# A change to a kernel

A Trainium2 kernel in raw Bass. Each change is traced through the code before it is run; then its result is given, and at the end why.

## The inputs

The reference program's inputs, by name, type and shape:

~~~text
L0_attn_u: float32 [4, 1024, 256]
L0_attn_log_neg_real: float32 [64]
L0_attn_imag: float32 [64]
L0_attn_B_mat: float32 [64, 256]
L0_attn_C_mat: float32 [256, 64]
L0_attn_D: float32 [256]
L0_attn_gamma: float32 [256]
L0_attn_beta: float32 [256]
L0_ffn_gate_w: float32 [64, 256]
L0_ffn_gate_bias: float32 [64]
L0_ffn_eg_w: float32 [64, 128, 256]
L0_ffn_eu_w: float32 [64, 128, 256]
L0_ffn_ed_w: float32 [64, 256, 128]
L0_ffn_sg_w: float32 [256, 256]
L0_ffn_su_w: float32 [256, 256]
L0_ffn_sd_w: float32 [256, 256]
L1_attn_Wq: float32 [256, 1024]
L1_attn_bq: float32 [1024]
L1_attn_Wk: float32 [256, 1024]
L1_attn_bk: float32 [1024]
L1_attn_Wv: float32 [256, 1024]
L1_attn_bv: float32 [1024]
L1_attn_Wo: float32 [1024, 256]
L1_attn_bo: float32 [256]
L1_ffn_w_gate: int32 [768, 256]
L1_ffn_w_up: int32 [768, 256]
L1_ffn_w_down: int32 [256, 768]
~~~

## The kernel

This version passes the check below. Parts that the changes do not touch are left out, as marked.

~~~python
import math
from contextlib import ExitStack
import concourse.bass as bass
from concourse import mybir
ALU = mybir.AluOpType
ACT = mybir.ActivationFunctionType
AX = mybir.AxisListType
F32 = mybir.dt.float32
BF16 = mybir.dt.bfloat16
I32 = mybir.dt.int32
P = 128
BATCH, SEQ, D = 4, 1024, 256
# ... lines 13 to 23 left out
STREAM = 32
FILLS, ZERO_ROW = 16, 4 * ROW
H, C = 16, 64
HC = H * C
# ... lines 28 to 35 left out
def view(ap, dims, offset=0):
    return bass.AP(tensor=ap.tensor, offset=ap.offset + offset, ap=[list(ap.ap[0])] + [list(d) for d in dims])
def wait(eng, sem, value):
    if isinstance(value, int) and value <= 0:
        return
    eng.wait_ge(sem, value)
# ... lines 42 to 45 left out
        self.eng, self.sem, self.n = eng, sem, 0
# ... lines 47 to 61 left out
    def sem(self, name):
        return self.ctx.enter_context(self.nc.semaphore(f"{self.tag}_{name}"))
# ... lines 64 to 67 left out
    k.before = a.sb("before", [P, P])
# ... lines 69 to 106 left out
def normalise_and_route(nc, k, io, scratch):
    with ExitStack() as ctx:
# ... lines 109 to 120 left out
        bank = [a.ps(f"bank{i}") for i in range(8)]
# ... lines 122 to 127 left out
        turned, evacuated, logit_done, score_done, zeroed = (
            a.sem(s) for s in ("turned", "evac", "logit", "score", "zeroed"))
# ... lines 130 to 138 left out
        with nc.Block(no_gpsimd_drain=True) as block:
            @block.sync
            def _(sp):
# ... lines 142 to 150 left out
                for q in range(FILLS):
                    sp.dma_start(fill[q].rearrange("p (r n) -> p r n", n=ZERO_ROW),
                                 view(k.zeros[:], [[0, SLOTS * ROW // (FILLS * P * ZERO_ROW)], [1, ZERO_ROW]])
# ... lines 154 to 167 left out
            def _(pool):
# ... lines 169 to 174 left out
                nc.gpsimd.memset(view(keep[:], [[E, HALF_TILES]]), 0.0).then_inc(masks, 1)
# ... lines 176 to 187 left out
            def _(act):
                lag = QUARTER + 2
                for n in range(NT + 3):
                    if n < NT:
                        act.wait_ge(turned, n + 1)
                        nc.scalar.copy(k.xnT[:, n], turn[n % 4]).then_inc(evacuated, 1)
# ... lines 194 to 198 left out
            def _(pe):
# ... lines 200 to 207 left out
                for n in range(NT + 2):
                    if n < NT:
# ... lines 210 to 213 left out
                        ins.then_inc(turned, 1)
# ... lines 215 to 228 left out
            def _(dve):
# ... lines 230 to 243 left out
                def select(h):
# ... lines 245 to 247 left out
                    c(v.tensor_tensor(sc, sc, view(gate_bias[:], [[0, HALF_TILES], [1, E]]), ALU.add))
                    c(v.tensor_reduce(gm[:], sc.rearrange("p n (g e) -> p n g e", g=GROUPS), AX.X, ALU.max))
                    other = view(gm[:], [[GROUPS, HALF_TILES], [0, GROUPS], [1, GROUPS]])
                    own = view(gm[:], [[GROUPS, HALF_TILES], [1, GROUPS], [0, GROUPS]])
                    a4 = view(cmpa[:], [[E, HALF_TILES], [GROUPS, GROUPS], [1, GROUPS]])
                    b4 = view(cmpb[:], [[E, HALF_TILES], [GROUPS, GROUPS], [1, GROUPS]])
                    c.mark(v.tensor_tensor(a4, other, own, ALU.is_gt))
                    c(v.tensor_tensor(b4, other, own, ALU.is_equal))
                    c(v.tensor_tensor(b4, b4, view(k.tri8[:], [[0, HALF_TILES], [GROUPS, GROUPS], [1, GROUPS]]), ALU.mult))
                    c(v.tensor_tensor(cmpa[:], cmpa[:], cmpb[:], ALU.add))
                    c(v.tensor_reduce(rank[:], a4, AX.X, ALU.add))
                    c(v.scalar_tensor_tensor(out=view(ms, [[EG, HALF_TILES * GROUPS], [1, EG]]),
                                             in0=view(rank[:], [[1, HALF_TILES * GROUPS], [0, EG]]), scalar=float(TOPG),
                                             in1=view(sc, [[EG, HALF_TILES * GROUPS], [1, EG]]),
# ... lines 262 to 265 left out
                    thr = view(top8[:, halves(h), :], [[8, HALF_TILES], [0, E]], TOPK - 1)
                    gt, eq, cb = (view(x[:], [[E, HALF_TILES], [1, E]]) for x in (cmpa, cmpb, cmpc))
# ... lines 268 to 273 left out
                    c(v.tensor_tensor(cb, cb, view(small[:], [[1, HALF_TILES], [0, E]]), ALU.is_le))
# ... lines 275 to 296 left out
                for q in range(4):
                    dve.wait_ge(cum_done, q + 1)
                    v.tensor_tensor(key[:, tiles(q), :], cum[q], view(base[:], [[0, QUARTER], [1, E]]), ALU.add
# ... lines 300 to 324 left out
                c(v.memset(view(fresh[:], [[STREAM, SLOT_BLOCKS // STREAM]]), 1.0))
# ... lines 326 to 329 left out
def fetch_weights(k, io, sp, i, j):
    at = i + j * STREAM
    rows = io["experts"].rearrange("(e p) d -> p e d", p=P)
    fetch = sp.value_load(k.fetch[0:1, at:at + 1], min_val=0, max_val=2 * E - 1)
    sp.dma_start(k.w[j][:].unsqueeze(1), rows[:, bass.ds(fetch // 2, 1), :], cond=fetch % 2).then_inc(k.w_in[j], 16)
def recurrence_and_shared(nc, k, io, scratch):
    with ExitStack() as ctx:
# ... lines 337 to 360 left out
        HALF = SEQ // 512
        pair = lambda x, p: x[:, 2 * p:2 * p + 2, :].rearrange("p n d -> p (n d)")
        with nc.Block(no_gpsimd_drain=True) as block:
# ... lines 364 to 369 left out
            def _(act):
# ... lines 371 to 386 left out
                for b in range(BATCH):
                    if b < BATCH - 1:
                        silu(2 * b + 2)
                    for p in range(4 * b, 4 * b + 4):
                        act.wait_ge(y_done, p + 1)
                        nc.scalar.copy(pair(xs, p), y[p % 2][:]).then_inc(u_done, 1)
# ... lines 393 to 556 left out
def routed_experts(nc, k, io, scratch):
    RING, HALF_RING = SLOT_BLOCKS // STREAM, SLOT_BLOCKS // STREAM // 2
    TURNS = STREAM
    with ExitStack() as ctx:
# ... lines 561 to 575 left out
        turned, xT_ready, gu_done, gate_ready, hid_ready, y_done, y_ready = (
            a.sem(s) for s in ("turned", "xT", "gu", "gate", "hid", "y_done", "y_ready"))
# ... lines 578 to 589 left out
        with nc.Block(no_gpsimd_drain=True) as block:
# ... lines 591 to 611 left out
            def _(pe):
                def turn(j, i):
# ... lines 614 to 617 left out
                    ins.then_inc(turned, 1)
# ... lines 619 to 632 left out
                def blocks(i):
                    begun = not (isinstance(i, int) and i == 0)
                    for j in range(RING):
# ... lines 636 to 638 left out
                        elif begun:
# ... lines 640 to 642 left out
                        elif begun:
# ... lines 644 to 649 left out
            def _(act):
                def keep(i, j):
                    act.wait_ge(y_done, done(i, j))
                    wait(act, y_out[j], i * 16)
                    nc.scalar.copy(yo[j][:], yp[j % 2][:]).then_inc(y_ready, 1)
                def blocks(i):
                    for j in range(RING):
# ... lines 657 to 661 left out
                        elif not (isinstance(i, int) and i == 0):
# ... lines 663 to 669 left out
            def _(dve):
                def find(i, u, h, step):
                    part, n = slice(h * HALF_RING, (h + 1) * HALF_RING), i * 2 + h
                    if step == 0:
# ... lines 674 to 676 left out
                        nc.vector.tensor_tensor(hit[:, part, :], xr[:, part, D:D + TOPK],
                                                view(own[:, 0, part], [[1, HALF_RING], [0, TOPK]]), ALU.is_equal
                                                ).then_inc(hit_done, 1)
                    elif step == 1:
# ... lines 681 to 683 left out
                    elif step == 2:
# ... lines 685 to 695 left out
                def choose(n, step):
# ... lines 697 to 701 left out
                    elif step == 1:
# ... lines 703 to 708 left out
                def add_states(n, step):
# ... lines 710 to 715 left out
                    elif step == 1:
# ... lines 717 to 727 left out
                def turn(i, u):
                    for j in range(RING):
                        dve.wait_ge(turned, done(i, j))
# ... lines 731 to 734 left out
                        elif not (isinstance(i, int) and i == 0):
# ... lines 736 to 756 left out
                c(nc.vector.tensor_tensor(k.choice_w[:], k.choice_w[:], view(weight_sum[:], [[0, TOPK], [1, NT]]), ALU.mult))
            @block.sync
            def _(sp):
                x_rows = scratch["slot_x"].rearrange("(b p) d -> p b d", p=P)
                def load_x(i, j):
                    wait(sp, turned, done(i, j) - RING)
# ... lines 763 to 784 left out
def combine(nc, k, io, scratch):
    with ExitStack() as ctx:
# ... lines 787 to 798 left out
        first_done, diag_ready, acc_done, summed, moments, pow_done, xn_done, turned, evacuated = (
            a.sem(s) for s in ("first", "diag", "acc", "summed", "moments", "pow", "xn", "turned", "evac"))
# ... lines 801 to 804 left out
        with nc.Block(no_gpsimd_drain=True) as block:
# ... lines 806 to 814 left out
            def _(dve):
# ... lines 816 to 822 left out
                def weights(step):
# ... lines 824 to 829 left out
                    elif step == 1:
# ... lines 831 to 836 left out
                    elif step == 2:
                        c(v.tensor_copy(parts[64:128, :], rest[64:128, :]))
                    elif step == 3:
                        c(v.tensor_tensor(rest[64:128, :], rest[64:128, :], parts[64:128, :], ALU.subtract))
                    elif step == 4:
# ... lines 842 to 851 left out
                def normalise(g):
# ... lines 853 to 858 left out
                    v.tensor_tensor(k.x[:, members(g), :], k.x[:, members(g), :],
                                    view(bo[:], [[0, GROUP], [1, D]]), ALU.add).then_inc(x2_done, 1)
# ... lines 861 to 880 left out
            def _(pe):
                for n in range(NT + AFTER):
# ... lines 883 to 890 left out
                    if n >= AFTER:
# ... lines 892 to 896 left out
                        ins.then_inc(turned, 1)
            @block.scalar
            def _(act):
# ... lines 900 to 907 left out
                for n in range(NT + AFTER):
                    if n + 2 < NT:
                        weigh(n + 2)
                    if n >= AFTER:
                        i = n - AFTER
                        act.wait_ge(turned, i + 1)
                        wait(act, xT_out[i % TURN_RING], 16 * (i // TURN_RING))
                        nc.scalar.copy(xT[:, i % TURN_RING], tr[i % 2][:]).then_inc(evacuated, 1)
                        act.wait_ge(evacuated, i + 1)
                        act.dma_start(scratch["xT"][i], xT[:, i % TURN_RING].rearrange("p c t -> p (c t)")
                                      ).then_inc(xT_out[i % TURN_RING], 16)
            @block.sync
            def _(sp):
                picked = scratch["picked"][0:T * TOPK, :].rearrange("(n p j) d -> n p (j d)", p=P, j=TOPK)
                def load(n):
                    wait(sp, summed, n - RING + 1)
                    sp.dma_start(y[n % RING][:].rearrange("p j d -> p (j d)"), picked[n]).then_inc(y_in[n % RING], 16)
                def store(g):
                    sp.wait_ge(x2_done, g + 1)
                    sp.dma_start(tokens(scratch["x2"])[:, members(g), :], k.x[:, members(g), :]).then_inc(x2_out, 16)
                for n in range(RING):
                    load(n)
                sp.dma_start(bo[:], io["bo"].partition_broadcast(P)).then_inc(bo_in, 16)
                for i, name in enumerate(("WqT", "WkT", "WvT")):
                    sp.dma_start(k.wqkv[i][:], io[name].rearrange("(c p) n -> p c n", p=P)).then_inc(w_in, 16)
                for i, name in enumerate(("bq", "bk", "bv")):
                    sp.dma_start(rest[:, i * HC:(i + 1) * HC], io[name].partition_broadcast(P)).then_inc(w_in, 16)
                sp.dma_start(k.wo[:], io["Wo"].rearrange("(c p) n -> p c n", p=P)).then_inc(w_in, 16)
                for i, (name, c) in enumerate((("wgT", DC), ("wuT", DC), ("wdT", HT))):
                    sp.dma_start(stage[i][:].rearrange("p (c n) -> p c n", c=c),
                                 io[name].rearrange("(c p) n -> p c n", p=P)).then_inc(w_in, 16)
                for n in range(RING, NT):
                    load(n)
                    if n % GROUP == 0 and n >= 3 * GROUP:
                        store(n // GROUP - 3)
                for g in range(NT // GROUP - 3, NT // GROUP):
                    store(g)
                sp.wait_ge(evacuated, NT)
                sp.dma_start(scratch["xT"][NT], xT[:, TURN_RING - 1].rearrange("p c t -> p (c t)")
                             ).then_inc(xT_out[TURN_RING - 1], 16)
                sp.wait_ge(x2_out, 16 * NT // GROUP)
                for j in range(TURN_RING):
                    sp.wait_ge(xT_out[j], 16 * (NT // TURN_RING + (j == TURN_RING - 1)))
RANGE = C // 2
HALF = RANGE * H
BLK = 8
NB = RANGE // BLK
ROWS = 4
FRONT = (ROWS - 1) * H
QL = FRONT + HALF
FULL, TAIL = ROWS * HALF, 64
LEAST = 65
HU = H // 2
NTRI = 2 * NB
TRI_ORDER = ((0, 7, 2, 5, 4, 3, 6, 1), (0, 1, 2, 3, 4, 7, 6, 5))
NCH = 3 * NTRI
S_RING, PV_RING = 6, 4
NUP = HT // 2
USES = {"U0": 1, "K0": 2, "K1": 3, "V1": 4, "U1": 5, "U2": 6, "Q0": 7, "V0": 8, "Q1": 9}
NWORK = len(USES)
LAG = 3
FIRST, BODY = 2, 10
def attention_and_ffn(nc, k, io, scratch):
    with ExitStack() as ctx:
        a = Alloc(nc, ctx, "at")
        wqkv, bias, part_rows, wo, wgT, wuT, wdT = k.wqkv, k.bias, k.part_rows, k.wo, k.wgT, k.wuT, k.wdT
        keep_max, keep_min = k.keep_max, k.keep_min
        s_slot = [a.sb(f"s{i}", [P, FULL + TAIL]) for i in range(S_RING)]
        pv_slot = [a.sb(f"pv{i}", [P, FULL + TAIL]) for i in range(PV_RING)]
        q = [a.sb(f"q{i}", [P, QL]) for i in range(2)]
        m = [a.sb(f"m{i}", [P, QL]) for i in range(2)]
        k_near, vv, fall = (a.sb(s, [P, HALF]) for s in ("k_near", "v", "fall"))
        k_far = [a.sb(f"k_far{u}", [P, HALF]) for u in range(2)]
        k_low, k_top = (a.sb(s, [P, H * C]) for s in ("k_low", "k_top"))
        xT = [a.sb(f"xT{i}", [P, DC, P]) for i in range(2)]
        x2 = a.sb("x2", [P, D])
        log_den, inv = (a.sb(s, [P, NB * P]) for s in ("log_den", "inv"))
        inv2 = log_den
        attnT = a.sb("attnT", [P, HC // P, P])
        gu_sb = a.sb("gu_sb", [P, NUP, 2, 2, P])
        hid = a.sb("hid", [P, NUP, 2, P])
        out_sb = a.sb("out_sb", [P, D])
        num, den = [a.ps(f"num{i}") for i in range(2)], [a.ps(f"den{i}") for i in range(2)]
        kp, vp = a.ps("kp"), a.ps("vp")
        work, misc = a.ps("work"), a.ps("misc")
# ... lines 993 to 1000 stand in the diff
            a.sem(s) for s in ("num_done", "den_done", "log_done", "inv_ready", "newton"))
        silu_done, hid_done, acc_done, y_ready, settled, zeroed = (
            a.sem(s) for s in ("silu", "hid", "acc", "y_ready", "settled", "zeroed"))
        def tile_loop(eng, tile):
            for t in range(FIRST):
                tile(t, t % 2)
            with eng.Fori(0, (NT - FIRST) // BODY) as i:
                for j in range(BODY):
                    tile(i * BODY + (FIRST + j), j % 2)
        def first(t):
            return isinstance(t, int) and t == 0
        def count(t, c):
            return t * NCH + (c + 1)
        def work_use(t, name):
            return t * NWORK + (5 + USES[name])
        def is_rect(c):
            return NTRI <= c < 2 * NTRI
        def unit_of(c):
            return 0 if c < NTRI else 1
        def triangle(c):
            start = TRI_ORDER[unit_of(c)][c % NTRI] * ROWS
            return start, (RANGE - start) * H
        def slot(ring, c):
            return ring[c % len(ring)]
        def part(ring, c):
            n = HALF if is_rect(c) else triangle(c)[1]
            return view(slot(ring, c)[:], [[n, ROWS], [1, n]], FULL - ROWS * n)
        def by_row(ap):
            return bass.AP(tensor=ap.tensor, offset=ap.offset, ap=[ap.ap[0], ap.ap[1], [H, RANGE], [1, H]])
        def by_query(x, c):
            if is_rect(c):
                return view(x, [[0, ROWS], [1, HALF]], FRONT)
            return view(x, [[-H, ROWS], [1, triangle(c)[1]]], FRONT)
        def by_key(x, c):
            if is_rect(c):
                return view(x, [[H, ROWS], [0, RANGE], [1, H]], (c - NTRI) * ROWS * H)
            start, n = triangle(c)
            return view(x, [[0, ROWS], [1, n]], start * H)
        def multiply(out, other, keys, c):
            if is_rect(c):
                return nc.vector.tensor_tensor(by_row(out), by_row(other), keys, ALU.mult)
            return nc.vector.tensor_tensor(out, other, keys, ALU.mult)
        with nc.Block() as block:
            @block.sync
            def _(sp):
                def load(t, u):
                    if not isinstance(t, int) or t >= 2:
                        sp.wait_ge(work_done, work_use(t - 2, "U2"))
                        settle(sp, settled)
                    sp.dma_start(xT[u][:].rearrange("p c t -> p (c t)"),
                                 scratch["xT"][bass.ds(t, 1)].rearrange("o p n -> (o p) n")).then_inc(xT_in[u], 16)
                def finish(t):
                    wait(sp, y_ready, t)
                    settle(sp, settled)
                    sp.dma_start(x2[:], tokens(scratch["x2"])[:, bass.ds(t, 1), :].rearrange("p o d -> p (o d)")
                                 ).then_inc(x2_in, 16)
                    sp.wait_ge(y_ready, t + 1)
                    settle(sp, settled)
                    sp.dma_start(tokens(io["out"])[:, bass.ds(t, 1), :].rearrange("p o d -> p (o d)"), out_sb[:]
                                 ).then_inc(y_out, 16)
                def tile(t, u):
                    load(t + 1, 1 - u)
                    if not first(t):
                        finish(t - 1)
                load(0, 0)
                tile_loop(sp, tile)
                finish(NT - 1)
# ... lines 1068 to 1103 stand in the diff
                    nc.gpsimd.memset(q[h][:, 0:FRONT], 0.0).then_inc(padded, 1)
# ... lines 1105 to 1112 stand in the diff
            def _(act):
                def keep_k(t, u, half, source=work):
                    act.wait_ge(scanned, t * 4 + (half * 2 + 2))
                    wait(act, kp_ready, t * 2 - 1)
                    for low, dst in ((0, k_near), (RANGE, k_far[u])):
                        ins = nc.scalar.copy(view(dst[:], [[H, RANGE], [1, HU]], half * HU),
                                             view(source[:], [[-1, RANGE], [C, HU]], low + RANGE - 1))
                    ins.then_inc(k_out, 1)
                def keep_q(t, h, use, source=work):
                    n = t * 2 + h
# ... lines 1123 to 1132 stand in the diff
                    wait(act, vp_ready, n)
                    nc.scalar.copy(vv[:], source[:]).then_inc(v_out, 1)
                def keep_up(t, r, use):
                    act.wait_ge(work_done, use)
                    wait(act, hid_done, t)
                    nc.scalar.copy(gu_sb[:, r].rearrange("p s h t -> p (s h t)"), work[:]).then_inc(up_out, 1)
                def show_k(t, u, h):
                    act.wait_ge(k_out, t * 2 + 2)
                    wait(act, mult_done, t * NCH + h * 2 * NTRI)
                    nc.scalar.copy(kp[:], (k_far[u] if h else k_near)[:]).then_inc(kp_ready, 1)
                def show_v(t, h):
                    act.wait_ge(v_out, t * 2 + (h + 1))
                    wait(act, pv_done, t * NCH + h * 2 * NTRI)
                    nc.scalar.copy(vp[:], vv[:]).then_inc(vp_ready, 1)
                def reciprocal(t, h):
                    n = t * 2 + h
                    act.wait_ge(den_done, count(t, NCH - 1 if h else NTRI - 1))
                    wait(act, newton, n * 3)
                    nc.scalar.activation(log_den[:], den[h][:], ACT.Ln).then_inc(log_done, 1)
                    act.wait_ge(log_done, n + 1)
                    nc.scalar.activation(inv[:], log_den[:], ACT.Exp, scale=-1.0).then_inc(inv_ready, 1)
                def silu(t):
                    act.wait_ge(up_out, t * NUP + NUP)
                    wait(act, acc_done, t)
                    nc.scalar.activation(hid[:], gu_sb[:, :, 0], ACT.Silu).then_inc(silu_done, 1)
                SHOW_V, SHOW_K_FAR, SHOW_K_NEXT = {1: 0, 17: 1}, 13, 21
                KEEP_Q1, KEEP_V1, KEEP_Q0, KEEP_V0 = 0, 13, 19, 22
                SUMS_PAST, SUMS_HERE = 2, 14
                KEEP_UP, SILU = {4: 0, 15: 1, 17: 2}, 18
                KEEP_K = {8: 0, 12: 1}
                def tile(t, u):
                    for c in range(NCH):
                        act.wait_ge(sub_done, count(t, c))
                        nc.scalar.activation(part(s_slot, c), part(s_slot, c), ACT.Exp, scale=C ** -0.5
                                             ).then_inc(exp_done, 1)
                        if c in SHOW_V:
                            show_v(t, SHOW_V[c])
                        if c == KEEP_Q1:
                            keep_q(t, 1, t * NWORK + 5)
                        if c == SUMS_PAST and not first(t):
                            reciprocal(t - 1, 1)
                        if c == SUMS_HERE:
                            reciprocal(t, 0)
                        if c == KEEP_V1:
                            keep_v(t * 2 + 1, work_use(t, "V1"))
                        if c in KEEP_UP:
                            r = KEEP_UP[c]
                            keep_up(t, r, work_use(t, f"U{r}"))
                        if c == SILU:
                            silu(t)
                        if c in KEEP_K:
                            keep_k(t + 1, 1 - u, KEEP_K[c])
                        if c == KEEP_Q0:
                            keep_q(t + 1, 0, work_use(t, "Q0"))
                        if c == KEEP_V0:
                            keep_v(t * 2 + 2, work_use(t, "V0"))
                        if c == SHOW_K_FAR:
                            show_k(t, u, 1)
                        if c == SHOW_K_NEXT:
                            show_k(t + 1, 1 - u, 0)
                keep_k(0, 0, 0)
                keep_k(0, 0, 1, source=first_k)
                keep_q(0, 0, 3, source=first_q)
                keep_v(0, 4, source=first_v)
                show_k(0, 0, 0)
                tile_loop(act, tile)
                reciprocal(NT - 1, 1)
            @block.vector
            def _(dve):
                v = nc.vector
                def products(t, c):
                    if c in (0, NTRI):
                        dve.wait_ge(q_out, t * 2 + (1 + unit_of(c)))
                    if c in (0, 2 * NTRI):
                        dve.wait_ge(kp_ready, t * 2 + (1 + c // (2 * NTRI)))
                    wait(dve, den_done, count(t, c - S_RING))
                    wait(dve, pv_done, count(t, c - S_RING))
                    multiply(part(s_slot, c), by_query(q[unit_of(c)][:], c), by_key(kp[:], c), c).then_inc(mult_done, 1)
                def times_v(t, c):
                    dve.wait_ge(exp_done, count(t, c))
                    if c in (0, 2 * NTRI):
                        dve.wait_ge(vp_ready, t * 2 + (1 + c // (2 * NTRI)))
                    wait(dve, num_done, count(t, c - PV_RING))
                    multiply(part(pv_slot, c), part(s_slot, c), by_key(vp[:], c), c).then_inc(pv_done, 1)
                def scan(t, half, step, use, source=work):
                    flat = lambda x: x[:].rearrange("p h c -> p (h c)")
# ... lines 1219 to 1230 stand in the diff
                        dve.wait_ge(inv_ready, n + 1)
                        v.tensor_tensor(den[h][:], den[h][:], inv[:], ALU.mult).then_inc(newton, 1)
                    elif step == 1:
                        dve.wait_ge(newton, n * 3 + 1)
                        v.scalar_tensor_tensor(out=inv2[:], in0=den[h][:], scalar=2.0, in1=inv[:],
                                               op0=ALU.subtract, op1=ALU.mult).then_inc(newton, 1)
                    else:
                        dve.wait_ge(newton, n * 3 + 2)
                        dve.wait_ge(num_done, count(t, NCH - 1 if h else NTRI - 1))
                        wait(dve, acc_done, t)
                        v.scalar_tensor_tensor(out=attnT[:, NB * h:NB * h + NB, :].rearrange("p c t -> p (c t)"),
                                               in0=num[h][:], scalar=-1.0, in1=inv2[:], op0=ALU.mult, op1=ALU.mult
                                               ).then_inc(newton, 1)
                def output(t):
                    dve.wait_ge(acc_done, t + 1)
                    dve.wait_ge(x2_in, 16 * (t + 1))
                    wait(dve, y_out, 16 * t)
                    v.tensor_tensor(out_sb[:], misc[:, 0:D], x2[:], ALU.add).then_inc(y_ready, 1)
                SCAN = {8: (0, 0), 9: (0, 1), 12: (1, 0), 13: (1, 1)}
# ... lines 1250 to 1255 stand in the diff
                            products(t, c)
                        if AHEAD <= c < BACK:
                            products(t, c + 1)
                        if c >= LAG:
                            times_v(t, c - LAG)
                        elif not first(t):
                            times_v(t - 1, NCH + c - LAG)
# ... lines 1263 to 1268 stand in the diff
                            divide(t, 0, DIVIDE_HERE[c])
                        if c == OUTPUT and not first(t):
                            output(t - 1)
# ... lines 1272 to 1277 stand in the diff
                    times_v(NT - 1, c)
                for step in range(3):
                    divide(NT - 1, 1, step)
                output(NT - 1)
            @block.tensor
            def _(pe):
                def project(t, u, which, half, into=work):
                    pe.wait_ge(xT_in[u], 8 * (t - u) + 16)
                    cols = slice(half * HALF, half * HALF + HALF)
                    for c in range(DC):
                        nc.tensor.matmul(into[:], xT[u][:, c, :], wqkv[which][:, c, cols], start=(c == 0), stop=False)
                    nc.tensor.matmul(into[:], part_rows[:], bias[:, which, cols], start=False, stop=True
                                     ).then_inc(work_done, 1)
                def up(u, r):
                    for s, w in ((0, wgT), (1, wuT)):
                        for h in range(2):
                            tile = 2 * r + h
                            for c in range(DC):
                                ins = nc.tensor.matmul(work[:, (2 * s + h) * P:(2 * s + h + 1) * P],
                                                       w[:, c, tile * P:(tile + 1) * P], xT[u][:, c, :],
                                                       start=(c == 0), stop=(c == DC - 1))
                    ins.then_inc(work_done, 1)
                def sum_rows(dst, ring, c):
                    buf, n = slot(ring, c), HALF if is_rect(c) else triangle(c)[1]
                    for x in range(ROWS):
                        late = 0 if is_rect(c) else x * H
                        for b in range(math.ceil((n - late) / P)):
                            at = FULL - (ROWS - x) * n + late + b * P
                            wide = max(LEAST, min(P, n - late - b * P))
                            ins = nc.tensor.matmul(dst[0:wide, b * P:(b + 1) * P], buf[:, at:at + wide], k.ident[:],
                                                   start=(c in (0, NTRI) and x == 0 and b == 0), stop=False,
                                                   is_transpose=True, skip_group_check=True)
                    return ins
                def sum_den(t, c):
                    h = unit_of(c)
                    if c in (0, NTRI):
                        wait(pe, newton, t * 6 + (3 * h - 4))
                    pe.wait_ge(exp_done, count(t, c))
                    sum_rows(den[h], s_slot, c).then_inc(den_done, 1)
                def sum_num(t, c):
                    h = unit_of(c)
                    if c in (0, NTRI):
                        wait(pe, newton, t * 6 + (3 * h - 3))
                    pe.wait_ge(pv_done, count(t, c))
                    sum_rows(num[h], pv_slot, c).then_inc(num_done, 1)
                def down(t, step):
                    if step == 0:
                        pe.wait_ge(hid_done, t + 1)
                        wait(pe, y_ready, t)
                    if step < 3:
                        for i in (2 * step, 2 * step + 1):
                            nc.tensor.matmul(misc[:, 0:D], hid[:, i // 2, i % 2, :], wdT[:, i, :], start=(i == 0),
                                             stop=False)
                        return
                    if step in (3, 5):
                        pe.wait_ge(newton, t * 6 + (3 if step == 3 else 6))
                    for i in (2 * step - 6, 2 * step - 5):
                        ins = nc.tensor.matmul(misc[:, 0:D], attnT[:, i, :], wo[:, i, :], start=False,
                                               stop=(i == HC // P - 1))
                    if step == 6:
                        ins.then_inc(acc_done, 1)
                DOWN_HERE, DOWN_PAST = {20: 0, 21: 1, 22: 2, 23: 3}, {2: 4, 5: 5, 8: 6}
                def prepare(t, u, c):
                    if c == 2:
                        pe.wait_ge(q_out, t * 2 + 2)
                        up(u, 0)
                    elif c == 4:
                        pe.wait_ge(up_out, t * NUP + 1)
                        project(t + 1, 1 - u, 1, 0)
                    elif c == 8:
                        pe.wait_ge(k_out, t * 2 + 3)
                        project(t + 1, 1 - u, 1, 1)
                    elif c == 12:
                        pe.wait_ge(k_out, t * 2 + 4)
                        project(t, u, 2, 1)
                    elif c == 14:
                        pe.wait_ge(v_out, t * 2 + 2)
                        up(u, 1)
                    elif c == 15:
                        pe.wait_ge(up_out, t * NUP + 2)
                        up(u, 2)
                    elif c == 17:
                        pe.wait_ge(up_out, t * NUP + 3)
# ... lines 1361 to 1366 stand in the diff
                        project(t + 1, 1 - u, 0, 1)
                def tile(t, u):
                    for c in range(NCH):
                        sum_den(t, c)
                        prepare(t, u, c)
                        if c:
                            sum_num(t, c - 1)
                        elif not first(t):
                            sum_num(t - 1, NCH - 1)
                        if c in DOWN_PAST and not first(t):
                            down(t - 1, DOWN_PAST[c])
                        if c in DOWN_HERE:
                            down(t, DOWN_HERE[c])
                project(0, 0, 1, 0)
                project(0, 0, 1, 1, into=first_k)
                project(0, 0, 0, 0, into=first_q)
                project(0, 0, 2, 0, into=first_v)
                pe.wait_ge(k_out, 1)
# ... lines 1385 to 1390 stand in the diff
                sum_num(NT - 1, NCH - 1)
                for step in range(4, 7):
                    down(NT - 1, step)
class Shared:
    pass
def lay_out_shared(k, a):
    first = {"xnT": (NT, D), "bT": (DC, P), "cT": (D,), "sgT": (DC, NSH * P), "suT": (DC, NSH * P), "sdT": (NSH, D),
             "gamma": (D,), "beta": (D,), "zeros": (ZERO_ROW,), "bu": (2, SEQ)}
    last = {"wq": (DC, HC), "wk": (DC, HC), "wv": (DC, HC), "wo": (HC // P, D), "wgT": (DC, HID), "wuT": (DC, HID),
            "wdT": (HT, D), "keep_max": (H // 2, C), "keep_min": (H // 2, C)}
    sizes = lambda table: sum(math.prod(shape) for shape in table.values())
    region = a.sb("region", [P, max(sizes(first), sizes(last))])
    def carve(table):
        parts, at = [], 0
        for shape in table.values():
            part = region[:, at:at + math.prod(shape)]
            at += math.prod(shape)
            parts.append(part.rearrange("p (a b) -> p a b", a=shape[0]) if len(shape) == 2 else part)
        return parts
    k.xnT, k.bT, k.cT, k.sgT, k.suT, k.sdT, k.gamma, k.beta, k.zeros, k.bu = carve(first)
    k.xs, k.xnT = k.xnT, k.xnT.rearrange("p n (c t) -> p n c t", c=DC)
    wq, wk, wv, k.wo, k.wgT, k.wuT, k.wdT, k.keep_max, k.keep_min = carve(last)
    k.wqkv = [wq, wk, wv]
    k.bias, k.part_rows = a.sb("bias", [P, 3, HC], BF16), a.sb("part_rows", [P, P], BF16)
def build(nc, io, scratch):
    k = Shared()
    with ExitStack() as outer:
        a = Alloc(nc, outer, "k")
        make_constants(nc, a, k)
        lay_out_shared(k, a)
        with ExitStack() as early:
            b = Alloc(nc, early, "e")
            k.x, k.xn = b.sb("x", [P, NT, D]), b.sb("xn", [P, NT, ROW])
            k.slot = b.sb("slot", [P, NT, 8], I32)
            k.choice_w = b.sb("choice_w", [P, TOPK, NT])
            k.fetch = b.sb("fetch", [P, SLOT_BLOCKS], I32)
            k.vec, k.skip = b.sb("vec", [P, 2]), b.sb("skip", [P, DC])
            k.slots_filled, k.scattered, k.ssm_in = b.sem("slots_filled"), b.sem("scattered"), b.sem("ssm_in")
            with ExitStack() as chosen:
                d = Alloc(nc, chosen, "c")
                k.comb, k.key, k.top8 = d.sb("comb", [P, NT, E]), d.sb("key", [P, NT, E]), d.sb("top8", [P, NT, 8])
                normalise_and_route(nc, k, io, scratch)
                k.mv, k.rstd = d.sb("mv", [P, NT, 2]), d.sb("rstd", [P, NT])
                k.w = [d.sb(f"w{j}", [P, 3 * D]) for j in range(STREAMS)]
                k.w_in = [d.sem(f"w_in{j}") for j in range(STREAMS)]
                recurrence_and_shared(nc, k, io, scratch)
                routed_experts(nc, k, io, scratch)
            combine(nc, k, io, scratch)
        attention_and_ffn(nc, k, io, scratch)
def kernel(**inputs):
    import numpy as np
    import concourse.bacc as bacc
    from concourse.bass_utils import run_bass_kernel_spmd
    g = {n: np.asarray(v) for n, v in inputs.items()}
    f0, f1, s0, a1 = "L0_ffn_", "L1_ffn_", "L0_attn_", "L1_attn_"
    def halves(w):
        return w.reshape(E, INTER, DC, P).transpose(0, 3, 2, 1).reshape(E * P, DC * INTER)
    def by_channel(w):
        return w.reshape(-1, H, 2, C // 2)[..., ::-1].transpose(0, 2, 3, 1).reshape(w.shape)
    arrays = {
        "u": g[s0 + "u"].reshape(T, D),
        "log_neg_real": g[s0 + "log_neg_real"].reshape(NS, 1), "imag": g[s0 + "imag"].reshape(NS, 1),
        "bT": g[s0 + "B_mat"].T, "cT": g[s0 + "C_mat"].T,
        "D": g[s0 + "D"].reshape(DC, P).T, "gamma": g[s0 + "gamma"], "beta": g[s0 + "beta"],
        "gate_wT": g[f0 + "gate_w"].T, "gate_bias": g[f0 + "gate_bias"],
        "experts": np.concatenate([halves(g[f0 + "eg_w"]), halves(g[f0 + "eu_w"]),
                                   g[f0 + "ed_w"].transpose(0, 2, 1).reshape(E * P, D)], axis=1),
        "sgT": g[f0 + "sg_w"].T, "suT": g[f0 + "su_w"].T, "sdT": g[f0 + "sd_w"].T,
        "WqT": by_channel(g[a1 + "Wq"]), "WkT": g[a1 + "Wk"], "WvT": by_channel(g[a1 + "Wv"]),
        "Wo": by_channel(g[a1 + "Wo"].T).T,
        "bq": by_channel(g[a1 + "bq"]), "bk": g[a1 + "bk"], "bv": by_channel(g[a1 + "bv"]),
        "bo": g[a1 + "bo"],
        "wgT": g[f1 + "w_gate"].T, "wuT": g[f1 + "w_up"].T, "wdT": g[f1 + "w_down"].T,
    }
    arrays = {n: np.ascontiguousarray(v) for n, v in arrays.items()}
    nc = bacc.Bacc("TRN2", target_bir_lowering=False, num_devices=1)
    io = {n: nc.dram_tensor(n, v.shape, mybir.dt.from_np(v.dtype), kind="ExternalInput").ap()
          for n, v in arrays.items()}
    io["out"] = nc.dram_tensor("out", (T, D), F32, kind="ExternalOutput").ap()
    scratch = {n: nc.dram_tensor(n, shape, F32).ap() for n, shape in (
# ... lines 1471 to 1475 left out
~~~

## The check

Each version is built for the chip and then run in the instruction-level simulator with its race detector on. The run must end, and the outputs must be finite and agree with the reference within bounds. A version can fail by a data race, a semaphore race, a deadlock, NaN or inf, wrong values, a read of memory that it has not written, or a refusal by the build. The simulator fills memory that was never written with NaN and refuses most reads of bytes that still belong to an earlier tile. The race detector takes semaphore waits and drains, with what follows from them, as order. Queue order serves between TensorE's matmuls and transposes, except in the row-tile case below; on another engine it does not order a compute instruction's write after an earlier compute instruction's read, whatever the distance. It also counts as data races, when nothing orders them, two engines on one PSUM bank and 32-partition quadrant, reads included; two matmuls from different row tiles of one tiling mode into one bank and quadrant; and two Pool instructions in which different Q7 cores both read or both write the same 16 partitions, the cores being counted from each operand's start partition. A wait on an engine's compute instruction covers its earlier compute instructions. Most reads of SBUF or PSUM bytes last written under another tensor's name are refused, padding included.

## Change 1, to the kernel above

~~~diff
--- before.py
+++ after.py
@@ -993,8 +993,9 @@
         first_k, first_q, first_v = num[0], num[1], den[1]
         x2_in, y_out, padded = (a.sem(s) for s in ("x2_in", "y_out", "padded"))
         xT_in = [a.sem(f"xT_in{u}") for u in range(2)]
-        work_done, k_out, q_out, v_out, up_out, scanned, max_step = (
-            a.sem(s) for s in ("work_done", "k_out", "q_out", "v_out", "up_out", "scanned", "max_step"))
+        work_done, k_out, q_out, v_out, up_out, scanned, max_step, max0_step = (
+            a.sem(s) for s in ("work_done", "k_out", "q_out", "v_out", "up_out", "scanned", "max_step",
+                              "max0_step"))
         kp_ready, vp_ready, mult_done, sub_done, exp_done, pv_done = (
             a.sem(s) for s in ("kp", "vp", "mult", "sub", "exp", "pv"))
         num_done, den_done, log_done, inv_ready, newton = (
@@ -1068,36 +1069,36 @@
                 sp.wait_ge(y_out, 16 * NT)
             @block.gpsimd
             def _(pool):
-                def maxima(t, h, step):
-                    n = t * 2 + h
+                def maxima(t, step):
+                    h = 1
                     turned = lambda x: view(x[:], [[-1, RANGE], [C, H]], h * RANGE + RANGE - 1)
                     rows = lambda x, at=0: view(x[:], [[H, RANGE], [1, H]], at)
                     if step == 0:
                         pool.wait_ge(scanned, t * 4 + 4)
-                        pool.wait_ge(q_out, n + 1)
+                        pool.wait_ge(q_out, t * 2 + 2)
                         nc.gpsimd.tensor_tensor(rows(m[h], FRONT), turned(k_top), rows(m[h], FRONT), ALU.mult).then_inc(max_step, 1)
                     elif step == 1:
                         nc.gpsimd.tensor_tensor(rows(fall), turned(k_low), rows(fall), ALU.mult).then_inc(max_step, 1)
                     else:
-                        pool.wait_ge(max_step, n * 3 + 2)
+                        pool.wait_ge(max_step, t * 3 + 2)
                         nc.gpsimd.tensor_tensor(m[h][:, FRONT:QL], m[h][:, FRONT:QL], fall[:], ALU.subtract
                                                 ).then_inc(max_step, 1)
                 def gated(t):
                     pool.wait_ge(silu_done, t + 1)
                     nc.gpsimd.tensor_tensor(hid[:], hid[:], gu_sb[:, :, 1], ALU.mult).then_inc(hid_done, 1)
-                MAXIMA_HERE, MAXIMA_NEXT = {3: 0, 4: 1, 5: 2}, {21: 0, 22: 1, 23: 2}
+                MAXIMA_HERE = {3: 0, 4: 1, 5: 2}
                 GATED = 20
                 def tile(t, u):
                     for c in range(NCH):
-                        if c in (0, NTRI):
-                            pool.wait_ge(max_step, t * 6 + (3 + 3 * unit_of(c)))
+                        if c == 0:
+                            pool.wait_ge(max0_step, t * 3 + 3)
+                        if c == NTRI:
+                            pool.wait_ge(max_step, t * 3 + 3)
                         pool.wait_ge(mult_done, count(t, c))
                         nc.gpsimd.tensor_tensor(part(s_slot, c), part(s_slot, c), by_query(m[unit_of(c)][:], c),
                                                 ALU.subtract).then_inc(sub_done, 1)
                         if c in MAXIMA_HERE:
-                            maxima(t, 1, MAXIMA_HERE[c])
-                        if c in MAXIMA_NEXT:
-                            maxima(t + 1, 0, MAXIMA_NEXT[c])
+                            maxima(t, MAXIMA_HERE[c])
                         if c == GATED:
                             gated(t)
                 for h in range(2):
@@ -1105,8 +1106,6 @@
                     nc.gpsimd.memset(m[h][:, 0:FRONT], 1.0e30).then_inc(padded, 1)
                 for t in pv_slot + s_slot:
                     nc.gpsimd.memset(t[:, FULL:FULL + TAIL], 0.0).then_inc(zeroed, 1)
-                for step in range(3):
-                    maxima(0, 0, step)
                 pool.wait_ge(padded, 4)
                 tile_loop(pool, tile)
             @block.scalar
@@ -1123,10 +1122,13 @@
                     act.wait_ge(work_done, use)
                     past = (t - 1) * NCH + (NCH if h else NTRI)
                     wait(act, mult_done, past)
+                    if h == 0:
+                        nc.scalar.copy(q[h][:, FRONT:QL], source[:]).then_inc(q_out, 1)
+                        return
                     nc.scalar.copy(q[h][:, FRONT:QL], source[:])
                     wait(act, sub_done, past)
                     nc.scalar.activation(m[h][:, FRONT:QL], source[:], ACT.Relu)
-                    wait(act, max_step, n * 3)
+                    wait(act, max_step, t * 3)
                     nc.scalar.activation(fall[:], source[:], ACT.Relu, scale=-1.0).then_inc(q_out, 1)
                 def keep_v(n, use, source=work):
                     act.wait_ge(work_done, use)
@@ -1219,12 +1221,27 @@
                     cols = slice(half * HALF, (half + 1) * HALF)
                     if step == 0:
                         dve.wait_ge(work_done, use)
-                        wait(dve, max_step, t * 6)
+                        wait(dve, max_step, t * 3)
+                        wait(dve, max0_step, t * 3)
                         v.tensor_tensor_scan(k_top[:, cols], flat(keep_max), source[:], 0.0, ALU.add, ALU.max
                                              ).then_inc(scanned, 1)
                     else:
                         v.tensor_tensor_scan(k_low[:, cols], flat(keep_min), source[:], 0.0, ALU.add, ALU.min
                                              ).then_inc(scanned, 1)
+                def maxima(t, step, source=work):
+                    turned = lambda x: view(x[:], [[-1, RANGE], [C, H]], RANGE - 1)
+                    rows = lambda x, at=0: view(x[:], [[H, RANGE], [1, H]], at)
+                    if step == 0:
+                        dve.wait_ge(q_out, t * 2 + 1)
+                        dve.wait_ge(scanned, t * 4 + 4)
+                        wait(dve, sub_done, (t - 1) * NCH + NTRI)
+                        v.tensor_tensor(rows(m[0], FRONT), turned(k_top), rows(source), ALU.mult).then_inc(max0_step, 1)
+                    elif step == 1:
+                        dve.wait_ge(max0_step, t * 3 + 1)
+                        v.tensor_tensor(rows(source), turned(k_low), rows(source), ALU.mult).then_inc(max0_step, 1)
+                    else:
+                        dve.wait_ge(max0_step, t * 3 + 2)
+                        v.tensor_tensor(m[0][:, FRONT:QL], source[:], m[0][:, FRONT:QL], ALU.max).then_inc(max0_step, 1)
                 def divide(t, h, step):
                     n = t * 2 + h
                     if step == 0:
@@ -1250,6 +1267,7 @@
                 DIVIDE_PAST, DIVIDE_HERE = {5: 0, 6: 1, 7: 2}, {20: 0, 21: 1, 22: 2}
                 OUTPUT = 14
                 AHEAD, BACK = 3, 8
+                MAXIMA_NEXT = {20: (0, 1), 21: (2,)}
                 def tile(t, u):
                     for c in range(NCH):
                         if not AHEAD < c <= BACK:
@@ -1263,6 +1281,8 @@
                         if c in SCAN:
                             half, step = SCAN[c]
                             scan(t + 1, half, step, work_use(t, f"K{half}"))
+                        for step in MAXIMA_NEXT.get(c, ()):
+                            maxima(t + 1, step)
                         if c in DIVIDE_PAST and not first(t):
                             divide(t - 1, 1, DIVIDE_PAST[c])
                         if c in DIVIDE_HERE:
@@ -1272,6 +1292,8 @@
                 for half in range(2):
                     for step in range(2):
                         scan(0, half, step, half + 1, source=(work, first_k)[half])
+                for step in range(3):
+                    maxima(0, step, source=first_q)
                 dve.wait_ge(padded, 4)
                 tile_loop(dve, tile)
                 for c in range(NCH - LAG, NCH):
@@ -1361,6 +1383,7 @@
                         project(t + 1, 1 - u, 0, 0)
                     elif c == 19:
                         pe.wait_ge(q_out, t * 2 + 3)
+                        pe.wait_ge(max0_step, t * 3 + 6)
                         project(t + 1, 1 - u, 2, 0)
                     elif c == 22:
                         pe.wait_ge(v_out, t * 2 + 3)
@@ -1385,6 +1408,7 @@
                 project(0, 0, 0, 1)
                 pe.wait_ge(k_out, 2)
                 pe.wait_ge(q_out, 1)
+                pe.wait_ge(max0_step, 3)
                 pe.wait_ge(v_out, 1)
                 pe.wait_ge(zeroed, PV_RING + S_RING)
                 tile_loop(pe, tile)
~~~

### Trace

1. Hunks in order.
 - Semaphores: adds `max0_step`.
 - Pool: `maxima` keeps only h=1. `max_step` counts 3 per tile. The c=0 wait moves to `max0_step`. The prologue `maxima(0, 0, step)` is removed.
 - ACT: `keep_q` for h=0 only copies into `q[0]` and increments `q_out`. For h=1 it waits for `max_step` t*3.
 - DVE scan: waits for `max_step` and `max0_step`, both t*3.
 - DVE: a new `maxima` writes `m[0]` and overwrites `source`, which is PSUM `work`, or `first_q` = `num[1]` in the prologue.
 - DVE loop: steps 0 and 1 at c=20 and step 2 at c=21, for tile t+1. Prologue: `maxima(0, step, source=first_q)`.
 - PE: new waits for `max0_step` at c=19 (3t+6) and before the loop (3).

2. Constants: RANGE=32, BLK=8, so NB=4, NTRI=8, NCH=24, HALF=512, S_RING=6, PV_RING=4, LAG=3.

3. Arithmetic. The old value was relu(q)*k_top - relu(-q)*k_low, which is q*k_top for q>0 and q*k_low for q<0. The new value is max(q*k_top, q*k_low). With k_top >= k_low from the max and min scans these agree, and each product rounds the same way. The `turned` offset RANGE-1 equals the old expression at h=0. Values are unchanged.

4. Operand legality. Step 0 reads `turned(k_top)` in SBUF and `rows(source)` in PSUM and writes SBUF. Step 1 reads SBUF and PSUM and writes fp32 PSUM. Step 2 reads PSUM and SBUF. Each has one PSUM input, which the Trainium skill's PSUM page allows VectorE, and PSUM writes of 4-byte dtype are legal there. The shapes are [32,16] against [32,16] and 512 against 512. No instruction has two SBUF inputs, so the quadrant rule does not arise.

5. Inside `maxima`: are the three DVE steps ordered? Step 1 overwrites `source`, which step 0 reads, and waits for 3t+1. Step 2 reads `source` and `m[0]` and waits for 3t+2, which covers both writers. Counting for maxima(0): increments 1, 2, 3; waits 1 and 2. For maxima(1): increments 4, 5, 6; waits 4 and 5. Every hazard has a wait.

6. Does ACT finish with `work` before DVE overwrites it? `q_out` gets 1 in the prologue, 2t+2 from c=0 of tile t, and 2t+3 from c=19. DVE maxima(t+1) waits for (t+1)*2+1 = 2t+3, and for h=0 the increment sits on the only ACT read of `source`. PE wrote `work` before that, through `act.wait_ge(work_done, use)`. Closed.

7. Does PE write `work` under the DVE? The next use is V0 at c=19, after `pe.wait_ge(max0_step, t * 3 + 6)`. After maxima(0) the count is 3; after maxima(t+1) it is 3t+6. For t=0 that is 6, for the last tile 3*NT+3, which is maxima(NT), also issued at c=20 and 21. So neither the write nor the bank overlaps. ACT's next read of `work`, V0 at c=22, follows that projection.

8. Prologue bank `num[1]`: PE projects Q0 there, `keep_q(0, 0, 3, source=first_q)` reads it, then DVE waits for `q_out` 1. PE's later projections go to `first_v` = `den[1]` and `work`, other banks. `pe.wait_ge(max0_step, 3)` precedes the loop, hence any `sum_num` into `num[1]`, whose first transpose has start set. The in-place product left there is therefore not added to anything.

9. `m[0]` against the Pool. Reads: `by_query(m[unit_of(c)])`, m[0] only for c<8. Pool at c=0 waits for `max0_step` 3t+3, the step 2 count of maxima(t). Reuse: maxima(t+1) step 0 waits for `sub_done` t*24+8, the last subtract of tile t on m[0]. For t=0 that is 8; maxima(0) computes -16 and skips, with no earlier reader. The padding 0:FRONT is written by Pool memsets and is disjoint from FRONT:QL; Pool waits for `padded` 4 before reading. The loop's DVE writes leave the padding alone.

10. `k_top` and `k_low`: the readers are Pool maxima(t) and DVE maxima(t). scan(t+1, half 0, step 0) at c=8 waits for `max_step` 3(t+1) and `max0_step` 3(t+1). Pool does three per tile at c=3, 4, 5, so the count after tile t is 3(t+1). DVE has 3 after the prologue and 3(t+1) before c=8 of tile t. The scans of `k_low` at c=9 and c=13 follow these waits on the same queue. RAW for DVE maxima: `dve.wait_ge(scanned, t * 4 + 4)` covers the four scans of that tile. Pool's own wait is the same count, and its q_out wait is 2t+2.

11. `fall`, `m[1]`: now used for h=1 only. ACT waits for `max_step` 3t before rewriting `fall`, which is step 2 of tile t-1, and for `sub_done` 24t before `m[1]`. At c=8 Pool waits for 3t+3. Pool step 2 waits for 3t+2, covering steps 0 and 1. The removed ACT writes to `m[0]` and `fall` for h=0 take their waits with them; `q[0]` keeps its `mult_done` wait, (t-1)*24+8.

12. Could the new wait at PE c=19 make a cycle? PE has by then done `sum_den` to 19 and `sum_num` to 17. DVE must reach c=21: `products(21)` needs `den_done` 15 and its own `pv_done` 15; `times_v(18)` needs `exp_done` 18 and `num_done` 14. All are available. DVE at c=20 also runs divide step 0, needing `inv_ready` from ACT at c=14, which needs `den_done` of chunk 7. maxima needs `q_out` 2t+3 from ACT c=19, which needs Q0 from PE at c=17 and exp 19, so `sub_done` 19 and `mult_done` 19, issued earlier. ACT waits for V0 only at c=22. Pool's `gated` at c=20 needs silu at ACT c=18. No edge returns to PE past c=19.

13. Prologue cycle: DVE scans wait for projections 1 and 2; ACT `keep_k` waits for the scans, then `keep_q` for work use 3; PE needs only `k_out` 1 before Q1 into `work`. maxima(0) then has `q_out` 1. `dve.wait_ge(padded, 4)` follows, and Pool memsets wait for nothing printed. It opens.

14. Semaphore races: `max0_step` is incremented by DVE alone, `max_step` by Pool alone, `q_out` by ACT alone. Each threshold is met by one chain of increments in queue order, and the waits inside `maxima` keep the DVE increments spaced. The body of `settle` is left out, but no line of it is altered. In the Fori tiles the new values are linear in t, like the existing ones.

15. Weighing: no fault was found. The riskiest access is step 1's in-place write of PSUM `work` at c=20. It is closed against ACT by the `q_out` wait in step 0 and against PE by `pe.wait_ge(max0_step, t * 3 + 6)`. The forecast is that it passes.

Verdict before the run: it passes the check (chance of passing: 88 in 100).

### Result

The version passed the check.

## Why change 1 passed

A near version failed with a data race:

~~~text
PsumBankConflict: PSUM bank conflict (core 0): Activation READ(at_num1) and the earlier DVE READ(at_num1) both use PSUM bank 1, partitions 0-31, and nothing orders them: the earlier instruction is DVE instruction #1629 and engine Activation is only synchronized with DVE instructions through #1628.
Prior Instruction I-16505 : DVE TensorTensor wait:S[at_scanned]>=4 out=[dt.float32@at_m0_set+48:[[560, 128], [1, 512]]] in=[dt.float32@at_k_top_set+31:[[1024, 128], [-1, 32], [64, 16]], dt.float32@at_num1_set:[[512, 128], [1, 512]]] op=AluOpType.mult  update:S[at_max0_step]++1
[cut]
~~~

From that version to this one:

~~~diff
--- before.py
+++ after.py
@@ -1229,14 +1229,13 @@
                         v.tensor_tensor_scan(k_low[:, cols], flat(keep_min), source[:], 0.0, ALU.add, ALU.min
                                              ).then_inc(scanned, 1)
-                def maxima(t, step, use, source=work):
+                def maxima(t, step, source=work):
                     turned = lambda x: view(x[:], [[-1, RANGE], [C, H]], RANGE - 1)
                     rows = lambda x, at=0: view(x[:], [[H, RANGE], [1, H]], at)
                     if step == 0:
-                        dve.wait_ge(work_done, use)
+                        dve.wait_ge(q_out, t * 2 + 1)
                         dve.wait_ge(scanned, t * 4 + 4)
                         wait(dve, sub_done, (t - 1) * NCH + NTRI)
                         v.tensor_tensor(rows(m[0], FRONT), turned(k_top), rows(source), ALU.mult).then_inc(max0_step, 1)
                     elif step == 1:
-                        dve.wait_ge(q_out, t * 2 + 1)
                         dve.wait_ge(max0_step, t * 3 + 1)
                         v.tensor_tensor(rows(source), turned(k_low), rows(source), ALU.mult).then_inc(max0_step, 1)
@@ -1269,5 +1268,5 @@
                 OUTPUT = 14
                 AHEAD, BACK = 3, 8
-                MAXIMA_NEXT = {19: (0,), 20: (1, 2)}
+                MAXIMA_NEXT = {20: (0, 1), 21: (2,)}
                 def tile(t, u):
                     for c in range(NCH):
@@ -1284,5 +1283,5 @@
                             scan(t + 1, half, step, work_use(t, f"K{half}"))
                         for step in MAXIMA_NEXT.get(c, ()):
-                            maxima(t + 1, step, work_use(t, "Q0"))
+                            maxima(t + 1, step)
                         if c in DIVIDE_PAST and not first(t):
                             divide(t - 1, 1, DIVIDE_PAST[c])
@@ -1295,5 +1294,5 @@
                         scan(0, half, step, half + 1, source=(work, first_k)[half])
                 for step in range(3):
-                    maxima(0, step, 3, source=first_q)
+                    maxima(0, step, source=first_q)
                 dve.wait_ge(padded, 4)
                 tile_loop(dve, tile)
~~~

The easiest break was the moment when ACT and DVE both read the projected Q for half 0. `keep_q` for h=0 still copies `source` into `q[0]`, and the new `maxima` step 0 reads the same PSUM bank: `work` in the loop, `first_q` = `num[1]` in the prologue.

In the near version step 0 waited on `dve.wait_ge(work_done, use)`, which orders it only after PE. The `q_out` wait came in step 1, before the in-place write. That covered the overwrite but left two reads of one bank unordered. The message shows this: DVE #1629 waits for `S[at_scanned]>=4`, reads `at_num1` and `at_k_top`, and writes `at_m0`, so it is step 0 of `maxima(0, ...)`. The Activation read is likely the `q[0]` copy in `keep_q(0, 0, 3, source=first_q)`.

The rule comes from the check, the message and the PSUM page: two engines on one bank and 32-partition quadrant conflict, reads included. Here `dve.wait_ge(q_out, t * 2 + 1)` stands in step 0. `q_out` reaches 1 on the prologue copy and 2t+3 on the copy at c=19, so every access by `maxima` follows ACT's only read. On the other side `pe.wait_ge(max0_step, t * 3 + 6)` holds back the next projection into `work`, and the count 3 holds back the loop.

On a chip. No chip run of this version is shown, and a pass in the simulator leaves that open.

The trace in hindsight. The forecast was right. Step 6 decided it: the `q_out` increment sits on ACT's only read of `source` for h=0, and step 0 of `maxima` waits for it. Step 6 frames this as guarding the overwrite; step 8 applies the same wait to `num[1]`, and step 15 places it in step 0. None of these steps says that two reads alone would have failed, which is what the near version shows. Step 3 rests on the contents of `keep_max` and `keep_min`, whose filling is left out; step 14 leaves the body of `settle` unseen. The pass settles, for the simulator, the doubts about values (step 3) and about a cycle at c=19 (step 12).

To carry over. When work on a PSUM operand moves to a second engine while the first still reads that bank, check that the second engine's first access, even a plain read, waits for the first engine's read to finish and not merely for the matmul that filled the bank.
